# PSUM bank assignment and issue order in the linear-attention phase: keys and values of the second batch row, attention products, output projection and router

A Trainium2 kernel in raw Bass, reviewed for correctness before it was run.

## The reference

~~~python
import numpy as np
import jax
import jax.numpy as jnp
def _softmax(x, axis=-1):
    return jax.nn.softmax(x, axis=axis)
def _gelu(x):
    return jax.nn.gelu(x, approximate=True)
def _silu(x):
    return jax.nn.silu(x)
def _sigmoid(x):
    return jax.nn.sigmoid(x)
def _layernorm(x, axis=-1, eps=1e-05):
    m = jnp.mean(x, axis=axis, keepdims=True)
    v = jnp.var(x, axis=axis, keepdims=True)
    return (x - m) / jnp.sqrt(v + eps)
def _scatter_add(tgt, idx, src, axis=0):
    return tgt.at[idx].add(src)
def _segment_sum(src, seg, n):
    return jax.ops.segment_sum(src, seg, n)
kernel_name = 'mk_hybrid_d1_jaxref_r8_85cd35'
def setup_inputs(seed: int=0):
    np.random.seed(seed)
    _w = jnp.asarray
    def _L0_attn_a_setup():
        import jax, jax.numpy as jnp
        import numpy as np
        B, T, C = (4, 512, 128)
        H = 16
        D = C // H
        EPS = 1e-06
        def _phi(x):
            return jax.nn.elu(x) + 1.0
        key = jax.random.key(seed)
        k1, k2, k3 = jax.random.split(key, 3)
        x = jax.random.normal(k1, (B, T, C), dtype=jnp.float32)
        Wqkv = jax.random.normal(k2, (3 * C, C), dtype=jnp.float32) * (1.0 / np.sqrt(C))
        Wproj = jax.random.normal(k3, (C, C), dtype=jnp.float32) * (1.0 / np.sqrt(C))
        bproj = jnp.zeros((C,), dtype=jnp.float32)
        return {'x': x, 'Wqkv': Wqkv, 'Wproj': Wproj, 'bproj': bproj}
    _L0_attn_a_in = _L0_attn_a_setup()
    def _L0_attn_b_setup():
        import jax, jax.numpy as jnp
        import numpy as np
        B, L, D, H, K = (8, 256, 128, 16, 31)
        D_CONV = D // H
        EPS = 1e-06
        key = jax.random.key(seed)
        ks = jax.random.split(key, 5)
        return {'x': jax.random.normal(ks[0], (B, L, D), dtype=jnp.float32), 'W_pe': jax.random.normal(ks[1], (D_CONV, 2 * K), dtype=jnp.float32) * 0.1, 'b_pe': jnp.zeros((2 * K,), dtype=jnp.float32), 'stt_energy': jnp.ones((1, H, 1, K), dtype=jnp.float32) + 0.02 * jax.random.normal(ks[2], (1, H, 1, K), dtype=jnp.float32), 'W_fc': jax.random.normal(ks[3], (D, D), dtype=jnp.float32) / jnp.sqrt(jnp.float32(D)), 'gamma': jnp.ones((D,), dtype=jnp.float32), 'beta': jnp.zeros((D,), dtype=jnp.float32)}
    _L0_attn_b_in = _L0_attn_b_setup()
    def _L0_ffn_setup():
        import math
        import jax, jax.numpy as jnp
        import numpy as np
        D_MODEL = 128
        D_FF = 512
        E = 8
        K = 2
        CAP_FACTOR = 1.25
        CLAMP = 10000.0
        LN_EPS = 1e-05
        B, S = (2, 256)
        key = jax.random.key(seed)
        ks = jax.random.split(key, 6)
        b12 = math.sqrt(6.0 / (D_MODEL + 2 * D_FF))
        b3 = math.sqrt(6.0 / (D_FF + D_MODEL))
        br = 0.02 * math.sqrt(3.0)
        return {'x': jax.random.normal(ks[0], (B, S, D_MODEL), dtype=jnp.float32), 'ln_gamma': jnp.ones((D_MODEL,), jnp.float32), 'ln_beta': jnp.zeros((D_MODEL,), jnp.float32), 'router_w': jax.random.uniform(ks[1], (E, D_MODEL), jnp.float32, -br, br), 'w12': jax.random.uniform(ks[2], (E, 2 * D_FF, D_MODEL), jnp.float32, -b12, b12), 'w3': jax.random.uniform(ks[3], (E, D_MODEL, D_FF), jnp.float32, -b3, b3)}
    _L0_ffn_in = _L0_ffn_setup()
    _d = {'L0_attn_a_x': _L0_attn_a_in['x'], 'L0_attn_a_Wqkv': _L0_attn_a_in['Wqkv'], 'L0_attn_a_Wproj': _L0_attn_a_in['Wproj'], 'L0_attn_a_bproj': _L0_attn_a_in['bproj'], 'L0_attn_b_W_pe': _L0_attn_b_in['W_pe'], 'L0_attn_b_b_pe': _L0_attn_b_in['b_pe'], 'L0_attn_b_stt_energy': _L0_attn_b_in['stt_energy'], 'L0_attn_b_W_fc': _L0_attn_b_in['W_fc'], 'L0_attn_b_gamma': _L0_attn_b_in['gamma'], 'L0_attn_b_beta': _L0_attn_b_in['beta'], 'L0_ffn_ln_gamma': _L0_ffn_in['ln_gamma'], 'L0_ffn_ln_beta': _L0_ffn_in['ln_beta'], 'L0_ffn_router_w': _L0_ffn_in['router_w'], 'L0_ffn_w12': _L0_ffn_in['w12'], 'L0_ffn_w3': _L0_ffn_in['w3']}
    _x0 = _d['L0_attn_a_x']
    _d['L0_attn_a_x'] = jax.random.normal(jax.random.fold_in(jax.random.key(seed), 1), (2, 2048, 128), dtype=_x0.dtype)
    del _x0
    return _d
def reference(L0_attn_a_x, L0_attn_a_Wqkv, L0_attn_a_Wproj, L0_attn_a_bproj, L0_attn_b_W_pe, L0_attn_b_b_pe, L0_attn_b_stt_energy, L0_attn_b_W_fc, L0_attn_b_gamma, L0_attn_b_beta, L0_ffn_ln_gamma, L0_ffn_ln_beta, L0_ffn_router_w, L0_ffn_w12, L0_ffn_w3):
    def _L0_attn_a_ref(x, Wqkv, Wproj, bproj):
        import jax, jax.numpy as jnp
        import numpy as np
        B, T, C = (4, 512, 128)
        H = 16
        D = C // H
        EPS = 1e-06
        def _phi(x):
            return jax.nn.elu(x) + 1.0
        b, t, c = x.shape
        qkv = jnp.einsum('btc,ec->bte', x, Wqkv)
        qkv = qkv.reshape(b, t, 3, H, D)
        q, k, v = (qkv[:, :, 0], qkv[:, :, 1], qkv[:, :, 2])
        q = _phi(q)
        k = _phi(k)
        kv = jnp.einsum('bnhd,bnhm->bhdm', k, v)
        k_sum = k.sum(axis=1)
        out = jnp.einsum('bnhd,bhdm->bnhm', q, kv)
        normalizer = jnp.einsum('bnhd,bhd->bnh', q, k_sum) + EPS
        out = out / normalizer[..., None]
        out = out.reshape(b, t, c)
        out = jnp.einsum('btc,oc->bto', out, Wproj) + bproj
        return out
    def _L0_attn_b_ref(x, W_pe, b_pe, stt_energy, W_fc, gamma, beta):
        import jax, jax.numpy as jnp
        import numpy as np
        B, L, D, H, K = (8, 256, 128, 16, 31)
        D_CONV = D // H
        EPS = 1e-06
        b, l, d_model = x.shape
        d = d_model // H
        residual = x
        avg = jnp.cumsum(x, axis=1) / jnp.arange(1, l + 1, dtype=x.dtype)[None, :, None]
        ci = avg.reshape(b, l, H, d).transpose(0, 2, 1, 3).reshape(b * H, l, d)
        pc = ci @ W_pe + b_pe
        dyn, gate = (pc[..., :K], pc[..., K:])
        stt = jnp.broadcast_to(stt_energy, (b, H, 1, K)).reshape(b * H, 1, K)
        energy = stt + jax.nn.sigmoid(gate) * dyn
        w = jax.nn.softmax(energy, axis=-1)
        t_idx = jnp.arange(l)[:, None]
        k_idx = jnp.arange(K)[None, :]
        w = jnp.where(t_idx + k_idx - (K - 1) >= 0, w, jnp.zeros((), x.dtype))
        padded = jnp.pad(ci, ((0, 0), (K - 1, 0), (0, 0)))
        out = jnp.zeros((b * H, l, d), dtype=x.dtype)
        for kk in range(K):
            out = out + w[:, :, kk:kk + 1] * padded[:, kk:kk + l, :]
        conv_loc = out.reshape(b, H, l, d).transpose(0, 2, 1, 3).reshape(b, l, d_model)
        v = conv_loc @ W_fc.T + residual
        mu = jnp.mean(v, axis=-1, keepdims=True)
        var = jnp.var(v, axis=-1, keepdims=True)
        v = (v - mu) / jnp.sqrt(var + EPS) * gamma + beta
        return v
    def _L0_ffn_ref(x, ln_gamma, ln_beta, router_w, w12, w3):
        import math
        import jax, jax.numpy as jnp
        import numpy as np
        D_MODEL = 128
        D_FF = 512
        E = 8
        K = 2
        CAP_FACTOR = 1.25
        CLAMP = 10000.0
        LN_EPS = 1e-05
        B, S = (2, 256)
        Bq, Sq, D = x.shape
        T = Bq * Sq
        mu = jnp.mean(x, axis=-1, keepdims=True)
        var = jnp.mean(jnp.square(x - mu), axis=-1, keepdims=True)
        xn = (x - mu) * jax.lax.rsqrt(var + LN_EPS) * ln_gamma + ln_beta
        xf = xn.reshape(T, D)
        logits = jnp.clip(xf @ router_w.T, -CLAMP, CLAMP)
        top_v, top_i = jax.lax.top_k(logits, K)
        m = jnp.max(top_v, axis=-1, keepdims=True)
        ev = jnp.exp(top_v - m)
        top_p = ev / (jnp.sum(ev, axis=-1, keepdims=True) + 1e-12)
        Stot = T * K
        experts = top_i.reshape(-1)
        weights = top_p.reshape(-1)
        tokens = jnp.repeat(jnp.arange(T), K)
        oh = (experts[:, None] == jnp.arange(E)[None, :]).astype(jnp.int32)
        pos = jnp.take_along_axis(jnp.cumsum(oh, axis=0) - 1, experts[:, None], axis=1)[:, 0]
        C = max(1, math.ceil(T * K * CAP_FACTOR / E))
        kept = pos < C
        slot = jnp.where(kept, experts * C + pos, E * C)
        buf = jnp.zeros((E * C + 1, D), x.dtype).at[slot].set(xf[tokens])
        xb = buf[:E * C].reshape(E, C, D)
        gu = jnp.einsum('ecd,efd->ecf', xb, w12)
        g, u = jnp.split(gu, 2, axis=-1)
        h = jax.nn.silu(g) * u
        yb = jnp.einsum('ecf,edf->ecd', h, w3).reshape(E * C, D)
        ys = yb[jnp.minimum(slot, E * C - 1)] * (weights * kept.astype(weights.dtype))[:, None]
        out = jnp.zeros((T, D), x.dtype).at[tokens].add(ys)
        return out.reshape(Bq, Sq, D)
    x = L0_attn_a_x
    x = x + _L0_attn_a_ref(_layernorm(x, axis=-1), L0_attn_a_Wqkv, L0_attn_a_Wproj, L0_attn_a_bproj)
    x = x + _L0_ffn_ref(_layernorm(x, axis=-1), L0_ffn_ln_gamma, L0_ffn_ln_beta, L0_ffn_router_w, L0_ffn_w12, L0_ffn_w3)
    x = x + _L0_attn_b_ref(_layernorm(x, axis=-1), L0_attn_b_W_pe, L0_attn_b_b_pe, L0_attn_b_stt_energy, L0_attn_b_W_fc, L0_attn_b_gamma, L0_attn_b_beta)
    x = x + _L0_ffn_ref(_layernorm(x, axis=-1), L0_ffn_ln_gamma, L0_ffn_ln_beta, L0_ffn_router_w, L0_ffn_w12, L0_ffn_w3)
    return x
_drawn_inputs = setup_inputs
def setup_inputs(seed=0):
    import zlib
    import numpy as np
    out = dict(_drawn_inputs(seed))
    spreads = {'L0_attn_a_bproj': (0.0, 0.1),
     'L0_attn_b_b_pe': (0.0, 0.1),
     'L0_attn_b_gamma': (1.0, 0.2),
     'L0_attn_b_beta': (0.0, 0.1),
     'L0_ffn_ln_gamma': (1.0, 0.2),
     'L0_ffn_ln_beta': (0.0, 0.1)}
    factors = {}
    for name, (base, spread) in spreads.items():
        noise = np.random.default_rng([zlib.crc32(name.encode()), seed]).standard_normal(out[name].shape)
        drawn = base * np.exp(spread * noise) if base else spread * noise
        out[name] = jnp.asarray(drawn.astype(out[name].dtype))
    for name, factor in factors.items():
        out[name] = (out[name] * factor).astype(out[name].dtype)
    return out
~~~

## The kernel before

This version passed the check below.

Parts that the change does not touch are left out, as marked.

~~~python
import concourse.bass as bass
from concourse import mybir
from contextlib import ExitStack
P = 128
SEED = 8
def hybrid_block(nc, x, wqkvT, wprojT, bproj, wpe, bpe, stt, wfcT, gammaB, betaB,
                 gammaF, betaF, routerT, w12T, w3T, out):
    fp32, fp32r, bf16, u32 = mybir.dt.float32, mybir.dt.float32r, mybir.dt.bfloat16, mybir.dt.uint32
    ALU = mybir.AluOpType
    ACT = mybir.ActivationFunctionType
    AX = mybir.AxisListType
    B, T, C = x.shape
    E = w12T.shape[0]
    F = w3T.shape[2] * P
    H, D = 16, 8
    K = 31
    KP = 32
    NT = B * T // P
    GT = 4
    GPB = T // (GT * P)
    NG = B * GPB
    GN = GT * P
    TOPK = 2
    CAP = -(-B * T * TOPK * 5 // (4 * E))
    SLOTS = E * CAP
    CT = CAP // P
    CH = 2
    NC = CT // CH
    FT = F // P
    HALO = K - 1
    PADROW = HALO + T + 2
    GROUPS, ALL = range(GPB), range(NG)
    FAR = 65536.0
    LN_EPS, ATT_EPS, CONV_EPS, CLAMP = 1e-5, 1e-6, 1e-6, 10000.0
    slots_in = nc.dram_tensor("slots_in", (SLOTS, C), fp32, kind="Internal").ap()
    slots_to = nc.dram_tensor("slots_to", (SLOTS, C + 1), fp32, kind="Internal").ap()
    y_sent = nc.dram_tensor("y_sent", (TOPK * NT * P, C), fp32, kind="Internal").ap()
    slots_out = nc.dram_tensor("slots_out", (SLOTS, C), fp32, kind="Internal").ap()
    ci_pad = nc.dram_tensor("ci_pad", (C, B, PADROW), fp32, kind="Internal").ap()
# ... lines 40 to 45 left out
    with ExitStack() as ctx:
        def sb(name, shape, dt=fp32):
            return ctx.enter_context(nc.sbuf_tensor(name, shape, dt))
        def sem(name):
            return ctx.enter_context(nc.semaphore(name))
# ... lines 51 to 76 left out
        X = sb("X", [P, NT, C])
# ... lines 78 to 83 left out
        arena = phase.enter_context(nc.sbuf_tensor("arena", [P, 10816], fp32))
        taps = [phase.enter_context(nc.sbuf_tensor(f"taps{n}", [P, D, GN + 24], fp32)) for n in range(2)]
# ... lines 86 to 168 left out
        bank = [ctx.enter_context(nc.psum_tensor(f"bank{n}", [P, 512], fp32)) for n in range(8)]
        s = {n: sem(n) for n in (
            "zero_rows", "zero_late", "x_in", "w_att", "w_conv", "consts_pool", "consts", "chain", "rooted",
            "var_a", "rstd_a", "xn_ready", "xnT_ready", "xnT_copied", "q_ready", "k_ready", "v_ready",
            "q_negs", "k_negs", "q_exps", "k_exps", "v_copied", "q_done", "k_done", "kv_added",
            "kv_ready", "on_ready", "att_ready", "attT_ready", "attT_copied", "proj_ready", "x_attended",
            "var_r", "rstd_r", "xf_ready", "xf_copied", "ids_ready", "xfT_ready", "xfT_copied", "logits_ready",
            "hits_ready", "gap_ready", "gap_exp", "pos_ready", "scatter_ready", "routed",
            "w_high", "w_split", "xbT_ready", "xbT_copied", "xbT_high", "xbT_low", "g_ready", "u_ready", "silu_ready", "hid_ready",
            "y_ready", "y_copied", "ids_copied",
# ... lines 179 to 202 left out
        def grp(i, q, r=0):
            return i * GPB + (q + 1 + NG * r + SEED)
        def half(i, q, r, per, start=SEED):
            return i * (16 * per * GPB // 2) + 16 * per * (q // 2 + 1 + NG // 2 * r + start)
        def rows_moved(i, q, r):
            return half(i, q, r, GT * TOPK, 0)
        def tile(i, q, j):
            return i * (GPB * GT) + (GT * q + j + 1 + SEED)
        def eighth(i, q, o):
            return i * (GPB * 8) + (8 * q + o + 1 + SEED)
        def chunk(i, b, c, r):
            return i * (2 * NC) + (b * NC + c + 1 + E * NC * r + SEED)
        def unit(i, b, c, f, r):
            return i * (4 * NC) + (2 * (b * NC + c) + f + 1 + 2 * E * NC * r + SEED)
        def split(i, b, r):
            return i * 2 + (b + 1 + E * r + SEED)
        def sent_by(i):
            return i * (16 * CT)
        def by_pair(i, r, per):
            return i * (16 * per) + 16 * per * (1 + E // 2 * r + SEED)
        def key_banks(i, q):
            return 4 * (q % 2) if i == 0 else 0
        def row(g):
            return divmod(g, GPB)
        def tiles_of(t, i, q):
            return t[:, bass.ds(i * (GPB * GT) + GT * q, GT)]
        def tile_of(t, i, q, j):
            return t[:, bass.ds(i * (GPB * GT) + (GT * q + j), 1)].squeeze(1)
        def over(t, axis, n):
            t = t.unsqueeze(axis)
            shape = list(t.shape)
            shape[axis] = n
            return t.to_broadcast(shape)
        block = ctx.enter_context(nc.Block())
        @block.sync
        def _(eng):
# ... lines 239 to 242 left out
            eng.dma_start(X[:, 0:rt, :], x_v[:, 0:rt, :]).then_inc(s["x_in"], 16)
            for dst, src in ((wqkv_sb, wqkvT), (wproj_sb, wprojT), (bproj_sb, bproj),
                             (router_sb, routerT), (gammaF_sb, gammaF), (betaF_sb, betaF)):
                eng.dma_start(dst[:, :], src).then_inc(s["w_att"], 16)
# ... lines 247 to 269 left out
            def expert_io(r):
# ... lines 271 to 279 left out
                with eng.Fori(0, E // 2 - 1) as i:
                    for b in range(2):
                        if r == 0:
                            store(i, b)
                        else:
                            wait_alone(eng, s["y_copied"], chunk(i, b, NC - 1, r))
                            wait_alone(eng, s["ids_copied"], split(i, b, 0))
# ... lines 287 to 296 left out
            def load_rows(i, b, r):
                to, slots = (xb[b][:, :, 0:C], slots_in_v) if r == 0 else (xb[b][:, :, :], slots_to_v)
                eng.dma_start(to, slots[bass.ds(i * 2 + b, 1)].squeeze(0)).then_inc(xb_loaded[b], 16)
            def store(i, b):
                wait_alone(eng, s["y_copied"], chunk(i, b, NC - 1, 0))
# ... lines 302 to 304 left out
            for g in ALL:
# ... lines 306 to 308 left out
                at = HALO + GN * q
                eng.dma_start(ci_pad[:, i, at:at + GN], ci[p][:, :]).then_inc(ci_stored[p], 16)
                eng.wait_ge(ci_stored[p], half(i, q, 0, 1))
                eng.wait_ge(s["prod_ready"], eighth(i, q, 7) - 16)
# ... lines 313 to 334 left out
        def _(eng):
# ... lines 336 to 377 left out
            def shift_x(i, q):
                eng.wait_ge(s["z_ready"], grp(i, q))
                xg = tiles_of(X, i, q)
                eng.tensor_tensor(xg, xg, over(betaB_sb[:, :], 1, GT), ALU.add).then_inc(s["x_shifted"], 1)
            def scatter(i, q, r, steps=range(GT * TOPK)):
                p = q % 2
# ... lines 384 to 412 left out
            def gather(i, q, r, steps=range(GT * TOPK)):
                p = q % 2
                if steps[0] == 0:
                    eng.wait_ge(s["combined"], grp(i, q, r) - 2)
                    eng.wait_ge(s["routed"], grp(i, q, r))
                    eng.tensor_copy(gather_idx[p][:, :].rearrange("p (j k) -> p j k", k=TOPK),
                                    tiles_of(gather_at, i, q)).then_inc(s["idx_copied"], 1)
# ... lines 420 to 521 left out
        @block.scalar
        def _(eng):
            seed(eng, "xnT_copied", "q_exps", "k_exps", "v_copied", "xfT_copied", "gap_exp",
                 "xbT_copied", "silu_ready", "tanh_ready", "exp_ready",
                 "xbT_high", "xf_copied", "z_ready", "v_normed", "attT_copied", "inv_widened", "inv_copied")
            def copy_rows(i, q):
                eng.wait_ge(s["xnT_ready"], grp(i, q))
                eng.wait_ge(s["v_ready"], grp(i, q) - 2)
                eng.activation(xnT[q % 2][:, :], bank[7][:, :], ACT.Copy).then_inc(s["xnT_copied"], 1)
            def copy_v(i, q):
                eng.wait_ge(s["v_ready"], grp(i, q))
                eng.wait_ge(s["kv_added"], grp(i, q) - 2)
                eng.activation(v_one[q % 2][:, :, 0:C], bank[2 + key_banks(i, q)][:, :].rearrange("p (j c) -> p j c", c=C),
                               ACT.Copy).then_inc(s["v_copied"], 1)
            def exps(i, q):
                eng.wait_ge(s["q_negs"], grp(i, q))
                eng.wait_ge(s["q_done"], grp(i, q) - 1)
                eng.activation(q_exp[:, :], q_neg[:, :], ACT.Exp).then_inc(s["q_exps"], 1)
                eng.wait_ge(s["k_negs"], grp(i, q))
                eng.wait_ge(s["k_done"], grp(i, q) - 1)
                eng.activation(k_exp[:, :], k_neg[:, :], ACT.Exp).then_inc(s["k_exps"], 1)
            def copy_att(i, q):
                eng.wait_ge(s["attT_ready"], grp(i, q))
                eng.wait_ge(s["proj_ready"], grp(i, q) - 2)
                eng.activation(attT[q % 2][:, :], bank[5][:, :], ACT.Copy).then_inc(s["attT_copied"], 1)
            def turned(i, q, r):
                p, bk = q % 2, bank[6]
                eng.wait_ge(s["xfT_ready"], grp(i, q, r))
                eng.wait_ge(s["logits_ready"], grp(i, q, r) - 2)
                eng.activation(xfT[p][:, :], bk[:, :], ACT.Identity, scale=gammaF_sb[:, 0:1],
                               bias=betaF_sb[:, 0:1]).then_inc(s["xfT_copied"], 1)
            def gap_exp(i, q, r):
                eng.wait_ge(s["gap_ready"], grp(i, q, r))
                eng.wait_ge(s["routed"], grp(i, q, r) - 1)
                eng.activation(e_gap[:, :], gap[:, :], ACT.Exp).then_inc(s["gap_exp"], 1)
            def experts(r):
                def copy_rows(i, n):
                    q = n % 2
                    b, c = n // NC, n % NC
# ... lines 561 to 565 left out
                    eng.wait_ge(s["xbT_copied"], chunk(i, b, c, r))
                    eng.activation(xbT_parts[q][0][:, :], xbT[q][:, :], ACT.Copy).then_inc(s["xbT_high"], 1)
                def silu(i, n, f):
                    eng.wait_ge(s["g_ready"], unit(i, n // NC, n % NC, f, r))
# ... lines 570 to 572 left out
                def pair(i, last=False):
                    for n in range(2 * NC):
                        silu(i, n, 0)
                        if n + 1 < 2 * NC:
                            copy_rows(i, n + 1)
                        elif not last:
                            copy_rows(i + 1, 0)
                        silu(i, n, 1)
                copy_rows(0, 0)
                with eng.Fori(0, E // 2 - 1) as i:
                    pair(i)
                pair(E // 2 - 1, last=True)
            eng.wait_ge(s["w_att"], 16 * 6)
            copy_rows(0, 0)
            for q in GROUPS:
                copy_v(0, q)
                if q + 1 < GPB:
                    copy_rows(0, q + 1)
                exps(0, q)
            for i in range(B):
                copy_att(i, 0)
                copy_att(i, 1)
                for q in GROUPS:
                    turned(i, q, 0)
                    if q + 2 < GPB:
                        copy_att(i, q + 2)
                    if i + 1 < B:
                        copy_rows(i + 1, q)
                        copy_v(i + 1, q)
                    gap_exp(i, q, 0)
                    if i + 1 < B:
                        exps(i + 1, q)
            experts(0)
            def tanh(i, q, j):
                eng.wait_ge(s["gate_ready"], tile(i, q, j))
                eng.wait_ge(s["gated_ready"], tile(i, q, j) - 2)
                eng.activation(th[j % 2][:, :, :], bank[j % 2][:, :].rearrange("p (k h) -> p k h", h=H),
                               ACT.Tanh, scale=0.5).then_inc(s["tanh_ready"], 1)
            def exp(i, q, j):
                eng.wait_ge(s["eT_ready"], tile(i, q, j))
# ... lines 613 to 617 left out
            def widen_inverse(i, q):
                eng.wait_ge(s["inv_ready"], grp(i, q))
                eng.activation(inv_wide[:, :, :, :], over(w_inv[:, :, :], 2, D), ACT.Copy).then_inc(s["inv_widened"], 1)
            def copy_inverse(i, q):
                eng.wait_ge(s["inv_spread"], grp(i, q))
                eng.activation(z_inv[:, :], bank[7][:, :], ACT.Copy).then_inc(s["inv_copied"], 1)
            def normed(norm, to, tile_at, ready):
                for j in range(GT):
                    ins = eng.activation(to[:, j, 0:C], tile_at(j), ACT.Identity, scale=rstd[norm][:, j:j + 1],
                                         bias=shift[norm][:, j:j + 1])
                ins.then_inc(s[ready], 1)
# ... lines 629 to 639 left out
            def copy_twin(i, q):
                eng.wait_ge(s["xf_ready"], grp(i, q, 1))
                eng.activation(xf_twin[q % 2][:, :, 0:C], xf[q % 2][:, :, 0:C], ACT.Copy).then_inc(s["xf_copied"], 1)
            for g in range(-2, NG + 1):
                late, now, next_ = g - 1 in ALL, g in ALL, g + 1 in ALL
# ... lines 645 to 670 left out
        def _(eng):
            seed(eng, "var_a", "xn_ready", "q_negs", "k_negs", "q_done", "k_done", "kv_ready", "att_ready",
                 "x_attended", "var_r", "xf_ready", "hits_ready", "gap_ready", "scatter_ready", "routed",
                 "xbT_low", "hid_ready", "y_copied", "combined", "var_z", "ci_ready", "gated_ready",
                 "max_ready", "prod_ready", "inv_ready", "conv_ready", "var_v")
            class Chain:
                def __init__(self, base):
                    self.base, self.n = base, 0
                def __call__(self, ins, apart=False):
                    self.n += 1
                    ins.then_inc(s["chain"], 1)
                    (wait_alone if apart else wait)(eng, s["chain"], self.base + self.n)
            def conv_consts(chain, step):
                if step < 4:
                    part = inv_count[:, T // 4 * step:T // 4 * (step + 1)]
                    chain(eng.reciprocal(part, part))
                if step == 4:
                    chain(eng.tensor_reduce(mod_head[:, :], ident[:, :].rearrange("p (k h) -> p h k", h=H),
                                            AX.X, ALU.add))
                    for n in range(2):
# ... lines 691 to 697 left out
                if step == 6:
                    chain(eng.tensor_scalar(dyn_w[:, :, :], dyn_w[:, :, :], 0.5, None, ALU.mult))
                    chain(eng.tensor_scalar(bpe_sb[:, 0, :, :], bpe_sb[:, 0, :, :], 0.5, None, ALU.mult))
                if step > 6:
                    at = 32 * (step - 7)
                    chain(eng.tensor_copy(bpe_hi[:, :, :, :], bpe_sb[:, :, :, :]))
                    chain(eng.tensor_copy(bpe_parts[at:at + 1, :, :, :], bpe_hi[at:at + 1, :, :, :]))
                    chain(eng.tensor_tensor(bpe_sb[:, :, :, :], bpe_sb[:, :, :, :], bpe_hi[:, :, :, :], ALU.subtract))
                if step == 9:
                    eng.memset(hits_before[0][:, :], 0.0).then_inc(s["consts"], 1)
                    eng.wait_ge(s["consts"], 1)
            def moments(chain, norm, tile_at, scale, eps):
# ... lines 710 to 714 left out
                chain(ins)
                eng.tensor_scalar(neg_mean[norm][:, :], mv[norm][:, :, 0], -1.0, None, ALU.mult)
                eng.tensor_scalar(var_eps[norm][:, :], mv[norm][:, :, 1], scale, eps, ALU.mult, ALU.add)\
                   .then_inc(s[f"var_{norm}"], 1)
            def center(norm, to, tile_at):
                for j in range(GT):
                    ins = eng.tensor_scalar(to[:, j, 0:C], tile_at(j), mv[norm][:, j, 0:1], rstd[norm][:, j:j + 1],
                                            ALU.subtract, ALU.mult)
                return ins
            def key_moments(chain, i, q):
                if q == 0:
                    eng.wait_ge(s["x_in"], 16 * (i + 1))
                moments(chain, "a", lambda j: tile_of(X, i, q, j), 1.0, LN_EPS)
            def key_rows(i, q):
                eng.wait_ge(s["rstd_a"], grp(i, q))
                eng.wait_ge(s["xnT_ready"], grp(i, q) - 2)
                center("a", xn[q % 2], lambda j: tile_of(X, i, q, j)).then_inc(s["xn_ready"], 1)
            def negatives(i, q):
                at = key_banks(i, q)
                eng.wait_ge(s["q_ready"], grp(i, q))
                eng.wait_ge(s["q_exps"], grp(i, q) - 1)
                eng.tensor_scalar(q_neg[:, :], bank[at][:, :], 0.0, None, ALU.min).then_inc(s["q_negs"], 1)
                eng.wait_ge(s["k_ready"], grp(i, q))
                eng.wait_ge(s["k_exps"], grp(i, q) - 1)
                eng.tensor_scalar(k_neg[:, :], bank[at + 1][:, :], 0.0, None, ALU.min).then_inc(s["k_negs"], 1)
            def phis(i, q):
                at = key_banks(i, q)
                eng.wait_ge(s["q_exps"], grp(i, q))
                eng.wait_ge(s["on_ready"], grp(i, q) - GPB)
                eng.scalar_tensor_tensor(q_phi[:, q, :], bank[at][:, :], 0.0, q_exp[:, :], ALU.max, ALU.add)\
                   .then_inc(s["q_done"], 1)
                eng.wait_ge(s["k_exps"], grp(i, q))
                eng.wait_ge(s["kv_added"], grp(i, q) - 2)
                eng.scalar_tensor_tensor(k_phi[q % 2][:, :], bank[at + 1][:, :], 0.0, k_exp[:, :], ALU.max, ALU.add)\
                   .then_inc(s["k_done"], 1)
            def states(i):
                eng.wait_ge(s["kv_added"], grp(i, GPB - 1))
                eng.wait_ge(s["on_ready"], grp(i, GPB - 1) - GPB)
                eng.tensor_tensor(kv[:, :, :], bank[3][:, 0:C].rearrange("p (h m) -> p h m", m=D),
                                  over(same_head[:, :], 2, D), ALU.mult)
                eng.tensor_scalar(k_sum[:, :], same_head[:, :], bank[3][:, C:C + 1], None,
                                  ALU.mult).then_inc(s["kv_ready"], 1)
            def normalize(chain, i, q):
                p = q % 2
                eng.wait_ge(s["on_ready"], grp(i, q))
                chain(eng.tensor_scalar(norm_r[p][:, :, :],
                                        bank[5][:, 0:GT * H].rearrange("p (j h) -> p j h", h=H),
                                        ATT_EPS, None, ALU.add))
                chain(eng.reciprocal(norm_r[p][:, :, :], norm_r[p][:, :, :]))
                eng.wait_ge(s["attT_ready"], grp(i, q) - 2)
                eng.tensor_tensor(att[p][:, :, :].rearrange("p j (h m) -> p (j h) m", m=D),
                                  bank[4][:, :].rearrange("p (a m) -> p a m", m=D),
                                  over(norm_r[p][:, :, :].rearrange("p j h -> p (j h)"), 2, D),
                                  ALU.mult).then_inc(s["att_ready"], 1)
            def attend(i, q):
                eng.wait_ge(s["proj_ready"], grp(i, q))
                xg = tiles_of(X, i, q)
                eng.tensor_tensor(xg, bank[6][:, :].rearrange("p (j c) -> p j c", c=C), xg,
                                  ALU.add).then_inc(s["x_attended"], 1)
                wait_alone(eng, s["x_attended"], grp(i, q))
            def route_moments(chain, i, q, r):
                moments(chain, "r", lambda j: tile_of(X, i, q, j), 1.0 + LN_EPS, LN_EPS * LN_EPS)
            def route_rows(i, q):
                p, r = q % 2, 0
                eng.wait_ge(s["rstd_r"], grp(i, q, r))
                if i * GPB + q >= 2:
                    eng.wait_ge(scattered[p], rows_moved(i, q - 2, r))
                eng.wait_ge(s["xfT_ready"], grp(i, q, r) - 2)
                center("r", xf[p], lambda j: tile_of(X, i, q, j)).then_inc(s["xf_ready"], 1)
            def choose(chain, i, q, r):
                p, bk = q % 2, bank[6]
                eng.wait_ge(s["logits_ready"], grp(i, q, r))
                chain(eng.tensor_scalar(logits[:, :, :], bk[:, 0:GT * E].rearrange("p (j e) -> p j e", e=E),
                                        -CLAMP, CLAMP, ALU.max, ALU.min), apart=True)
                for j in range(GT):
                    ins = eng.max(top[:, j, :], logits[:, j, :])
                chain(ins, apart=True)
                for j in range(GT):
# ... lines 793 to 806 left out
            def place(chain, i, q, r):
# ... lines 808 to 811 left out
                chain(eng.tensor_reduce(pos[:, :, :], masked[:, :, :, :], AX.X, ALU.add))
                eng.tensor_scalar(kept[:, :, :], pos[:, :, :], float(CAP), None, ALU.is_lt)
                eng.tensor_scalar(far[:, :, :], pos[:, :, :], float(CAP), FAR, ALU.is_ge, ALU.mult)
                chain(eng.scalar_tensor_tensor(slot[:, :, :], expert[:, :, :], float(CAP), pos[:, :, :],
# ... lines 816 to 819 left out
                if r == 0:
                    chain(eng.tensor_scalar(tiles_of(gather_at, i, q), slot[:, :, :], float(SLOTS - 1), None, ALU.min))
                eng.wait_ge(s["gap_exp"], grp(i, q, r))
                chain(eng.tensor_scalar(den[:, :], e_gap[:, :], 1.0, 1e-12, ALU.add, ALU.add))
                chain(eng.reciprocal(prob[:, :, 0], den[:, :]))
                chain(eng.tensor_tensor(prob[:, :, 1], e_gap[:, :], prob[:, :, 0], ALU.mult))
                eng.tensor_tensor(tiles_of(route_w, i, q), prob[:, :, :], kept[:, :, :], ALU.mult)\
                   .then_inc(s["routed"], 1)
            def experts(r, once=None):
                def low_rows(i, n):
                    b, c, q = n // NC, n % NC, n % 2
# ... lines 831 to 952 left out
            def biggest(i, q, j):
                eng.wait_ge(s["energy_ready"], tile(i, q, j))
                eng.wait_ge(s["sub_ready"], tile(i, q, j) - 2)
                eng.tensor_reduce(e_max[j % 2][:, :], energy[j % 2][:, 0:K, :].rearrange("p k h -> p h k"),
                                  AX.X, ALU.max).then_inc(s["max_ready"], 1)
            def product(i, q, o):
                p, g, odd = q % 2, o // 2, o % 2
# ... lines 960 to 977 left out
            def v_rows(chain, i, q):
# ... lines 979 to 981 left out
                xg = tiles_of(X, i, q)
                chain(eng.tensor_tensor(xg, xg, v_hat[:, :, :], ALU.add), apart=True)
            chain = Chain(n0)
            for g in range(-2, NG + 1):
# ... lines 986 to 1040 left out
                assert chain.n == 2 * GPB, chain.n
        @block.tensor
        def _(eng):
            seed(eng, "xnT_ready", "q_ready", "k_ready", "v_ready", "kv_added", "on_ready", "proj_ready",
                 "xfT_ready", "logits_ready", "pos_ready", "xbT_ready", "g_ready", "u_ready", "y_ready",
                 "zT_ready", "gate_ready", "dyn_ready", "eT_ready", "prod_added", "norm_ready", "v_out",
                 "attT_ready", "inv_spread")
            eng.wait_ge(s["consts_pool"], 2)
            eng.wait_ge(s["w_att"], 16 * 6)
            def turn_x(i, q):
                eng.wait_ge(s["xn_ready"], grp(i, q))
                eng.wait_ge(s["xnT_copied"], grp(i, q) - 1)
                for j in range(GT):
                    mm = eng.transpose(bank[7][:, P * j:P * (j + 1)], xn[q % 2][:, j, :], ident[:, :])
                mm.then_inc(s["xnT_ready"], 1)
            def keys(i, q):
                p, at, sets = q % 2, key_banks(i, q), 2 if i == 0 else 1
                eng.wait_ge(s["xnT_copied"], grp(i, q))
                eng.wait_ge(s["q_done"], grp(i, q) - sets)
                eng.matmul(bank[at][:, :], wqkv_sb[:, 0:C], xnT[p][:, :], start=True, stop=True)\
                   .then_inc(s["q_ready"], 1)
                eng.wait_ge(s["k_done"], grp(i, q) - sets)
                eng.wait_ge(s["v_copied"], grp(i, q) - sets)
                for n, name in ((1, "k_ready"), (2, "v_ready")):
                    for j in range(GT):
                        mm = eng.matmul(bank[at + n][:, C * j:C * (j + 1)], xnT[p][:, P * j:P * (j + 1)],
                                        wqkv_sb[:, C * n:C * (n + 1)], start=True, stop=True)
                    mm.then_inc(s[name], 1)
            def add_kv(i, q):
                p = q % 2
                eng.wait_ge(s["k_done"], grp(i, q))
                eng.wait_ge(s["v_copied"], grp(i, q))
                for j in range(GT):
                    mm = eng.matmul(bank[3][:, 0:C + 1], k_phi[p][:, P * j:P * (j + 1)], v_one[p][:, j, :],
                                    start=(q == 0 and j == 0), stop=(q == GPB - 1 and j == GT - 1))
                mm.then_inc(s["kv_added"], 1)
            def query(i, q):
                p = q % 2
                if q == 0:
                    eng.wait_ge(s["kv_ready"], i + 1 + SEED)
                eng.wait_ge(s["att_ready"], grp(i, q) - 1)
                eng.wait_ge(s["attT_copied"], grp(i, q) - 1)
                for j in range(GT):
                    rows = q_phi[:, q, P * j:P * (j + 1)]
                    eng.matmul(bank[4][:, C * j:C * (j + 1)], rows, kv[:, :, :].rearrange("p h m -> p (h m)"),
                               start=True, stop=True)
                    mm = eng.matmul(bank[5][:, H * j:H * (j + 1)], rows, k_sum[:, :], start=True, stop=True)
                mm.then_inc(s["on_ready"], 1)
            def turn_att(i, q):
                p = q % 2
                eng.wait_ge(s["att_ready"], grp(i, q))
                for j in range(GT):
                    mm = eng.transpose(bank[5][:, P * j:P * (j + 1)], att[p][:, j, :], ident[:, :])
                mm.then_inc(s["attT_ready"], 1)
            def project_att(i, q):
                p = q % 2
                eng.wait_ge(s["attT_copied"], grp(i, q))
                eng.wait_ge(s["x_attended"], grp(i, q) - 1)
                eng.wait_ge(s["routed"], grp(i, q) - (1 if q == 0 else 2))
                for j in range(GT):
                    to = bank[6][:, C * j:C * (j + 1)]
                    eng.matmul(to, attT[p][:, P * j:P * (j + 1)], wproj_sb[:, :], start=True, stop=False)
                    mm = eng.matmul(to, ones_f[0:1, 0:P], bproj_sb[0:1, :], start=False, stop=True)
                mm.then_inc(s["proj_ready"], 1)
            def turn_rows(i, q, r):
                p, bk = q % 2, bank[6]
                eng.wait_ge(s["xf_ready"], grp(i, q, r))
                eng.wait_ge(s["routed"], grp(i, q, r) - 1)
                if r == 0:
                    eng.wait_ge(s["x_attended"], grp(i, min(q + 1, GPB - 1)))
                for j in range(GT):
                    mm = eng.transpose(bk[:, P * j:P * (j + 1)], xf[p][:, j, 0:C], ident[:, :])
                mm.then_inc(s["xfT_ready"], 1)
            def router(i, q, r):
                p, bk = q % 2, bank[6]
                eng.wait_ge(s["xfT_copied"], grp(i, q, r))
                for j in range(GT):
                    mm = eng.matmul(bk[:, E * j:E * (j + 1)], xfT[p][:, P * j:P * (j + 1)], router_sb[:, :],
                                    start=True, stop=True)
                mm.then_inc(s["logits_ready"], 1)
            def count(i, q, r):
                p, bk = q % 2, bank[6]
                eng.wait_ge(s["hits_ready"], grp(i, q, r))
                rows = hits[p][:, :, :].rearrange("p j e -> p (j e)")
                eng.matmul(bk[:, 0:GT * E], before[:, :], rows, start=True, stop=False, skip_group_check=True)
                for n in range(1, GT):
                    eng.matmul(bk[:, n * E:GT * E], ones[:, 0:P], rows[:, 0:(GT - n) * E],
                               start=False, stop=False, skip_group_check=True)
                eng.matmul(bk[:, 0:GT * E].rearrange("p (j e) -> p j e", e=E), ones[:, 0:P],
                           over(hits_before[p][:, :], 1, GT), start=False, stop=True,
                           skip_group_check=True).then_inc(s["pos_ready"], 1)
            def experts(r):
                def turn(i, n):
# ... lines 1134 to 1137 left out
                    for t in range(CH):
                        mm = eng.transpose(bank[q][:, P * t:P * (t + 1)], xb[b][:, CH * c + t, 0:C], ident[:, :])
                    mm.then_inc(s["xbT_ready"], 1)
                def product(to, ws, xs):
                    eng.matmul(to, ws[1], xs[0], start=True, stop=False)
                    eng.matmul(to, ws[0], xs[1], start=False, stop=False)
                    return eng.matmul(to, ws[0], xs[0], start=False, stop=True)
                def up(i, n, f):
                    b, c, q = n // NC, n % NC, n % 2
# ... lines 1147 to 1150 left out
                    eng.wait_ge(s["hid_ready"], unit(i, b, c, f, r) - 2)
                    for half_of, at, name in ((0, 2, "g_ready"), (1, 4, "u_ready")):
                        for a in range(2):
                            col = F * half_of + P * (2 * f + a)
                            mm = product(bank[at + f][:, CH * P * a:CH * P * (a + 1)],
                                         [t[:, col:col + P] for t in w12_parts[b]], [t[:, :] for t in xbT_parts[q]])
                        mm.then_inc(s[name], 1)
# ... lines 1158 to 1183 left out
                down(E // 2 - 1, 2 * NC - 1)
            turn_x(0, 0)
            for q in GROUPS:
                keys(0, q)
                if q + 1 < GPB:
                    turn_x(0, q + 1)
                if q:
                    add_kv(0, q - 1)
            add_kv(0, GPB - 1)
            for i in range(B):
                query(i, 0)
                turn_att(i, 0)
                query(i, 1)
                project_att(i, 0)
                turn_att(i, 1)
                for q in GROUPS:
                    if q + 1 < GPB:
                        project_att(i, q + 1)
                    if q + 2 < GPB:
                        query(i, q + 2)
                    turn_rows(i, q, 0)
                    if q + 2 < GPB:
                        turn_att(i, q + 2)
                    if i + 1 < B:
                        turn_x(i + 1, q)
                        keys(i + 1, q)
                    router(i, q, 0)
                    if i + 1 < B and q:
                        add_kv(i + 1, q - 1)
                    count(i, q, 0)
                if i + 1 < B:
                    add_kv(i + 1, GPB - 1)
            experts(0)
            eng.wait_ge(s["consts"], 1)
            def turn_z(i, q):
                eng.wait_ge(s["inv_copied"], grp(i, q) - 2)
                eng.wait_ge(s["z_ready"], grp(i, q))
                eng.wait_ge(s["ci_ready"], grp(i, q) - 1)
                for j in range(GT):
                    mm = eng.transpose(bank[7][:, P * j:P * (j + 1)], z[(i * GPB + q) % 3][:, j, :], ident[:, :])
                mm.then_inc(s["zT_ready"], 1)
            def logit(i, q, j):
# ... lines 1226 to 1228 left out
                eng.wait_ge(s["gated_ready"], tile(i, q, j) - 2)
                for at, w, part, name in ((0, gate_w, 1, "gate_ready"), (2, dyn_w, 0, "dyn_ready")):
                    bk = bank[at + j % 2][:, :]
                    eng.matmul(bk, ci[q % 2][:, P * j:P * (j + 1)], w[:, :, :].rearrange("p k h -> p (k h)"),
                               start=True, stop=False)
                    eng.matmul(bk, ones[:, 0:P], bpe_parts[:, part, :, :].rearrange("p k h -> p (k h)"),
                               start=False, stop=True).then_inc(s[name], 1)
            def turn_e(i, q, j):
                eng.wait_ge(s["sub_ready"], tile(i, q, j))
                eng.wait_ge(s["exp_ready"], tile(i, q, j) - 1)
                rows = e_sub[j % 2][:, :, :].rearrange("p k h -> p (k h)")
                for g in range(4):
                    mm = eng.transpose(bank[4][:, P * g:P * (g + 1)], rows[:, P * g:P * (g + 1)], ident[:, :])
                mm.then_inc(s["eT_ready"], 1)
            def weigh(i, q):
                eng.wait_ge(s["exp_ready"], tile(i, q, GT - 1))
                eng.wait_ge(s["ci_ready"], min(grp(i, q) + 1, grp(B - 1, GPB - 1)))
                for j in range(GT):
                    for g in range(4):
# ... lines 1248 to 1250 left out
            def spread(i, q):
                eng.wait_ge(s["inv_widened"], grp(i, q))
                for j in range(GT):
                    mm = eng.transpose(bank[7][:, P * j:P * (j + 1)],
                                       inv_wide[:, j, :, :].rearrange("p d h -> p (d h)"), ident[:, :])
                mm.then_inc(s["inv_spread"], 1)
            def add(i, q, o):
# ... lines 1258 to 1264 left out
            def project(i, q):
                eng.wait_ge(s["routed"], grp(i, q, 1) - 1)
                eng.matmul(bank[6][:, :], ident[:, :], z[(i * GPB + q) % 3][:, :, :].rearrange("p j c -> p (j c)"),
                           start=True, stop=False, skip_group_check=True)
                eng.wait_ge(s["conv_ready"], grp(i, q))
# ... lines 1270 to 1321 left out
def kernel(**inputs):
# ... lines 1323 to 1327 left out
    H, D, K = 16, 8, 31
# ... lines 1329 to 1332 left out
    arrays = {
# ... lines 1334 to 1337 left out
        "wpe": np.tile(a["attn_b_W_pe"], (H, 1)),
# ... lines 1339 to 1351 left out
    args = [nc.dram_tensor(n, v.shape, mb.dt.from_np(v.dtype), kind="ExternalInput").ap() for n, v in arrays.items()]
    out = nc.dram_tensor("out", a["attn_a_x"].shape, mb.dt.from_np(np.dtype("float32")), kind="ExternalOutput").ap()
# ... lines 1354 to 1357 left out
~~~

## The change

The change moves the attention output projection out of bank 6, so that projecting and routing no longer wait for each other there. Values of the second batch row share bank 7 with the transposed rows. In the last batch row the attention groups alternate between two sets of three banks, since the key banks are idle by then. Tensor and scalar work is reordered so that the next row's transposes and the router's matmuls are issued sooner.

~~~diff
--- before.py
+++ after.py
@@ -220,9 +220,13 @@
             return i * (16 * CT)
         def by_pair(i, r, per):
             return i * (16 * per) + 16 * per * (1 + E // 2 * r + SEED)
         def key_banks(i, q):
-            return 4 * (q % 2) if i == 0 else 0
+            return [bank[n] for n in ((0, 1, 7) if i else (4, 5, 6) if q % 2 else (0, 1, 2))]
+        def att_banks(i, q):
+            return [bank[n] for n in ((0, 1, 7) if i == B - 1 and q % 2 else (4, 5, 2))]
+        def att_sets(i, q):
+            return 2 if i == B - 1 and q else 1
         def row(g):
             return divmod(g, GPB)
         def tiles_of(t, i, q):
             return t[:, bass.ds(i * (GPB * GT) + GT * q, GT)]
@@ -530,9 +534,9 @@
                 eng.activation(xnT[q % 2][:, :], bank[7][:, :], ACT.Copy).then_inc(s["xnT_copied"], 1)
             def copy_v(i, q):
                 eng.wait_ge(s["v_ready"], grp(i, q))
                 eng.wait_ge(s["kv_added"], grp(i, q) - 2)
-                eng.activation(v_one[q % 2][:, :, 0:C], bank[2 + key_banks(i, q)][:, :].rearrange("p (j c) -> p j c", c=C),
+                eng.activation(v_one[q % 2][:, :, 0:C], key_banks(i, q)[2][:, :].rearrange("p (j c) -> p j c", c=C),
                                ACT.Copy).then_inc(s["v_copied"], 1)
             def exps(i, q):
                 eng.wait_ge(s["q_negs"], grp(i, q))
                 eng.wait_ge(s["q_done"], grp(i, q) - 1)
@@ -542,9 +546,9 @@
                 eng.activation(k_exp[:, :], k_neg[:, :], ACT.Exp).then_inc(s["k_exps"], 1)
             def copy_att(i, q):
                 eng.wait_ge(s["attT_ready"], grp(i, q))
                 eng.wait_ge(s["proj_ready"], grp(i, q) - 2)
-                eng.activation(attT[q % 2][:, :], bank[5][:, :], ACT.Copy).then_inc(s["attT_copied"], 1)
+                eng.activation(attT[q % 2][:, :], att_banks(i, q)[1][:, :], ACT.Copy).then_inc(s["attT_copied"], 1)
             def turned(i, q, r):
                 p, bk = q % 2, bank[6]
                 eng.wait_ge(s["xfT_ready"], grp(i, q, r))
                 eng.wait_ge(s["logits_ready"], grp(i, q, r) - 2)
@@ -593,12 +597,13 @@
                 copy_att(i, 0)
                 copy_att(i, 1)
                 for q in GROUPS:
                     turned(i, q, 0)
+                    if i + 1 < B:
+                        copy_rows(i + 1, q)
                     if q + 2 < GPB:
                         copy_att(i, q + 2)
                     if i + 1 < B:
-                        copy_rows(i + 1, q)
                         copy_v(i + 1, q)
                     gap_exp(i, q, 0)
                     if i + 1 < B:
                         exps(i + 1, q)
@@ -729,24 +734,24 @@
                 eng.wait_ge(s["rstd_a"], grp(i, q))
                 eng.wait_ge(s["xnT_ready"], grp(i, q) - 2)
                 center("a", xn[q % 2], lambda j: tile_of(X, i, q, j)).then_inc(s["xn_ready"], 1)
             def negatives(i, q):
-                at = key_banks(i, q)
+                at_q, at_k, _ = key_banks(i, q)
                 eng.wait_ge(s["q_ready"], grp(i, q))
                 eng.wait_ge(s["q_exps"], grp(i, q) - 1)
-                eng.tensor_scalar(q_neg[:, :], bank[at][:, :], 0.0, None, ALU.min).then_inc(s["q_negs"], 1)
+                eng.tensor_scalar(q_neg[:, :], at_q[:, :], 0.0, None, ALU.min).then_inc(s["q_negs"], 1)
                 eng.wait_ge(s["k_ready"], grp(i, q))
                 eng.wait_ge(s["k_exps"], grp(i, q) - 1)
-                eng.tensor_scalar(k_neg[:, :], bank[at + 1][:, :], 0.0, None, ALU.min).then_inc(s["k_negs"], 1)
+                eng.tensor_scalar(k_neg[:, :], at_k[:, :], 0.0, None, ALU.min).then_inc(s["k_negs"], 1)
             def phis(i, q):
-                at = key_banks(i, q)
+                at_q, at_k, _ = key_banks(i, q)
                 eng.wait_ge(s["q_exps"], grp(i, q))
                 eng.wait_ge(s["on_ready"], grp(i, q) - GPB)
-                eng.scalar_tensor_tensor(q_phi[:, q, :], bank[at][:, :], 0.0, q_exp[:, :], ALU.max, ALU.add)\
+                eng.scalar_tensor_tensor(q_phi[:, q, :], at_q[:, :], 0.0, q_exp[:, :], ALU.max, ALU.add)\
                    .then_inc(s["q_done"], 1)
                 eng.wait_ge(s["k_exps"], grp(i, q))
                 eng.wait_ge(s["kv_added"], grp(i, q) - 2)
-                eng.scalar_tensor_tensor(k_phi[q % 2][:, :], bank[at + 1][:, :], 0.0, k_exp[:, :], ALU.max, ALU.add)\
+                eng.scalar_tensor_tensor(k_phi[q % 2][:, :], at_k[:, :], 0.0, k_exp[:, :], ALU.max, ALU.add)\
                    .then_inc(s["k_done"], 1)
             def states(i):
                 eng.wait_ge(s["kv_added"], grp(i, GPB - 1))
                 eng.wait_ge(s["on_ready"], grp(i, GPB - 1) - GPB)
@@ -755,22 +760,23 @@
                 eng.tensor_scalar(k_sum[:, :], same_head[:, :], bank[3][:, C:C + 1], None,
                                   ALU.mult).then_inc(s["kv_ready"], 1)
             def normalize(chain, i, q):
                 p = q % 2
+                sums, norms, _ = att_banks(i, q)
                 eng.wait_ge(s["on_ready"], grp(i, q))
                 chain(eng.tensor_scalar(norm_r[p][:, :, :],
-                                        bank[5][:, 0:GT * H].rearrange("p (j h) -> p j h", h=H),
+                                        norms[:, 0:GT * H].rearrange("p (j h) -> p j h", h=H),
                                         ATT_EPS, None, ALU.add))
                 chain(eng.reciprocal(norm_r[p][:, :, :], norm_r[p][:, :, :]))
                 eng.wait_ge(s["attT_ready"], grp(i, q) - 2)
                 eng.tensor_tensor(att[p][:, :, :].rearrange("p j (h m) -> p (j h) m", m=D),
-                                  bank[4][:, :].rearrange("p (a m) -> p a m", m=D),
+                                  sums[:, :].rearrange("p (a m) -> p a m", m=D),
                                   over(norm_r[p][:, :, :].rearrange("p j h -> p (j h)"), 2, D),
                                   ALU.mult).then_inc(s["att_ready"], 1)
             def attend(i, q):
                 eng.wait_ge(s["proj_ready"], grp(i, q))
                 xg = tiles_of(X, i, q)
-                eng.tensor_tensor(xg, bank[6][:, :].rearrange("p (j c) -> p j c", c=C), xg,
+                eng.tensor_tensor(xg, att_banks(i, q)[2][:, :].rearrange("p (j c) -> p j c", c=C), xg,
                                   ALU.add).then_inc(s["x_attended"], 1)
                 wait_alone(eng, s["x_attended"], grp(i, q))
             def route_moments(chain, i, q, r):
                 moments(chain, "r", lambda j: tile_of(X, i, q, j), 1.0 + LN_EPS, LN_EPS * LN_EPS)
@@ -1049,22 +1055,24 @@
             eng.wait_ge(s["w_att"], 16 * 6)
             def turn_x(i, q):
                 eng.wait_ge(s["xn_ready"], grp(i, q))
                 eng.wait_ge(s["xnT_copied"], grp(i, q) - 1)
+                if i:
+                    eng.wait_ge(s["v_copied"], grp(i, q) - 1)
                 for j in range(GT):
                     mm = eng.transpose(bank[7][:, P * j:P * (j + 1)], xn[q % 2][:, j, :], ident[:, :])
                 mm.then_inc(s["xnT_ready"], 1)
             def keys(i, q):
                 p, at, sets = q % 2, key_banks(i, q), 2 if i == 0 else 1
                 eng.wait_ge(s["xnT_copied"], grp(i, q))
                 eng.wait_ge(s["q_done"], grp(i, q) - sets)
-                eng.matmul(bank[at][:, :], wqkv_sb[:, 0:C], xnT[p][:, :], start=True, stop=True)\
+                eng.matmul(at[0][:, :], wqkv_sb[:, 0:C], xnT[p][:, :], start=True, stop=True)\
                    .then_inc(s["q_ready"], 1)
                 eng.wait_ge(s["k_done"], grp(i, q) - sets)
                 eng.wait_ge(s["v_copied"], grp(i, q) - sets)
                 for n, name in ((1, "k_ready"), (2, "v_ready")):
                     for j in range(GT):
-                        mm = eng.matmul(bank[at + n][:, C * j:C * (j + 1)], xnT[p][:, P * j:P * (j + 1)],
+                        mm = eng.matmul(at[n][:, C * j:C * (j + 1)], xnT[p][:, P * j:P * (j + 1)],
                                         wqkv_sb[:, C * n:C * (n + 1)], start=True, stop=True)
                     mm.then_inc(s[name], 1)
             def add_kv(i, q):
                 p = q % 2
@@ -1077,38 +1085,35 @@
             def query(i, q):
                 p = q % 2
                 if q == 0:
                     eng.wait_ge(s["kv_ready"], i + 1 + SEED)
-                eng.wait_ge(s["att_ready"], grp(i, q) - 1)
-                eng.wait_ge(s["attT_copied"], grp(i, q) - 1)
+                eng.wait_ge(s["att_ready"], grp(i, q) - att_sets(i, q))
+                eng.wait_ge(s["attT_copied"], grp(i, q) - att_sets(i, q))
                 for j in range(GT):
                     rows = q_phi[:, q, P * j:P * (j + 1)]
-                    eng.matmul(bank[4][:, C * j:C * (j + 1)], rows, kv[:, :, :].rearrange("p h m -> p (h m)"),
+                    eng.matmul(att_banks(i, q)[0][:, C * j:C * (j + 1)], rows, kv[:, :, :].rearrange("p h m -> p (h m)"),
                                start=True, stop=True)
-                    mm = eng.matmul(bank[5][:, H * j:H * (j + 1)], rows, k_sum[:, :], start=True, stop=True)
+                    mm = eng.matmul(att_banks(i, q)[1][:, H * j:H * (j + 1)], rows, k_sum[:, :], start=True, stop=True)
                 mm.then_inc(s["on_ready"], 1)
             def turn_att(i, q):
                 p = q % 2
                 eng.wait_ge(s["att_ready"], grp(i, q))
                 for j in range(GT):
-                    mm = eng.transpose(bank[5][:, P * j:P * (j + 1)], att[p][:, j, :], ident[:, :])
+                    mm = eng.transpose(att_banks(i, q)[1][:, P * j:P * (j + 1)], att[p][:, j, :], ident[:, :])
                 mm.then_inc(s["attT_ready"], 1)
             def project_att(i, q):
                 p = q % 2
                 eng.wait_ge(s["attT_copied"], grp(i, q))
-                eng.wait_ge(s["x_attended"], grp(i, q) - 1)
-                eng.wait_ge(s["routed"], grp(i, q) - (1 if q == 0 else 2))
-                for j in range(GT):
-                    to = bank[6][:, C * j:C * (j + 1)]
+                eng.wait_ge(s["x_attended"], grp(i, q) - att_sets(i, q))
+                for j in range(GT):
+                    to = att_banks(i, q)[2][:, C * j:C * (j + 1)]
                     eng.matmul(to, attT[p][:, P * j:P * (j + 1)], wproj_sb[:, :], start=True, stop=False)
                     mm = eng.matmul(to, ones_f[0:1, 0:P], bproj_sb[0:1, :], start=False, stop=True)
                 mm.then_inc(s["proj_ready"], 1)
             def turn_rows(i, q, r):
                 p, bk = q % 2, bank[6]
                 eng.wait_ge(s["xf_ready"], grp(i, q, r))
                 eng.wait_ge(s["routed"], grp(i, q, r) - 1)
-                if r == 0:
-                    eng.wait_ge(s["x_attended"], grp(i, min(q + 1, GPB - 1)))
                 for j in range(GT):
                     mm = eng.transpose(bk[:, P * j:P * (j + 1)], xf[p][:, j, 0:C], ident[:, :])
                 mm.then_inc(s["xfT_ready"], 1)
             def router(i, q, r):
@@ -1201,16 +1206,17 @@
                         project_att(i, q + 1)
                     if q + 2 < GPB:
                         query(i, q + 2)
                     turn_rows(i, q, 0)
+                    if i + 1 < B:
+                        turn_x(i + 1, q)
                     if q + 2 < GPB:
                         turn_att(i, q + 2)
+                    router(i, q, 0)
                     if i + 1 < B:
-                        turn_x(i + 1, q)
                         keys(i + 1, q)
-                    router(i, q, 0)
-                    if i + 1 < B and q:
-                        add_kv(i + 1, q - 1)
+                        if q:
+                            add_kv(i + 1, q - 1)
                     count(i, q, 0)
                 if i + 1 < B:
                     add_kv(i + 1, GPB - 1)
             experts(0)
~~~

## The check

The check is the build for the chip, then a run in the instruction-level simulator with its race detector on. The run must end, and the outputs must be finite and agree with the reference within bounds. The ways it can end:

A. it passes
B. a data race: two accesses to the same memory (SBUF, PSUM or DRAM) that nothing orders, a PSUM bank conflict among them
C. a semaphore race: a wait that different increments can meet, or an increment or clear that is not ordered with a wait and can change what the wait sees
D. deadlock or hang: instructions wait on each other for ever, whether the build finds the cycle, the simulator stops, or the run times out
E. NaN or inf turns up in an output or on the way
F. wrong values: finite, but they differ from the reference by more than the check allows
G. a read of memory that was never written or still holds another tile's data, or an access out of bounds
H. the build refuses the kernel: no space, an operand or instruction that the hardware rules do not allow, or a check of the builder such as low-precision accumulation
I. the chip stops the program with an error

## The review, before the run

Sizes: B=2, GPB=4, NG=8, SEED=8, so `grp(0,q)`=9+q and `grp(1,q)`=13+q. No increment is added or removed, so every semaphore keeps its count. Only banks, waits and order change.

**Bank 7, row 1 (least trusted).** It holds the transposes of `turn_x(1,q)` and then the values of `keys(1,q)`.
- Before the values are written, `keys` waits `s["xnT_copied"], grp(i, q)`, so `copy_rows(1,q)` has read the transposes.
- Before the next transposes, `turn_x` waits `s["v_copied"], grp(i, q) - 1`. For (1,1) that is 13, the increment of `copy_v(1,0)`. For (1,0) it is 12, from (0,3).
- `project_att(1,1)` first writes bank 7 as a projection. `add_kv(1,3)` already made the tensor engine wait for `v_copied` 16.
- `project_att(1,3)` waits `x_attended` 16-2=14, which is `attend(1,1)`.

**Bank 2.** It last holds values of (0,2). `add_kv(0,3)` waits `v_copied` 12 before any projection. In row 0 each projection waits for the previous attend. For (1,0) the wait is 12, attend (0,3). For (1,2) it is 15-2=13, attend (1,0). Row 1 keys no longer touch bank 2.

**Banks 0 and 1.** `query(1,1)` follows `add_kv(1,3)` (`k_done` 16) and `kv_ready`, so the vector reads in `phis(1,3)` are past. Before the change, `query(0,0)` reused banks 4 and 5 in the same way. `query(1,3)` waits `att_ready` and `attT_copied` at 14, group (1,1).

**Banks 4 and 5.** `query(1,0)` waits 12, group (0,3), because `att_sets` is 1 at q=0. `query(1,2)` waits 13, group (1,0). `turn_att` reuses the norms bank only after `att_ready` of its own group.

**Bank 6.** It now serves only the router after the row 0 values. `turn_rows` waits `routed` of the previous group, `router` waits `xfT_copied`, and `count` waits `hits_ready`. The removed `routed` and `x_attended` waits only guarded the projection there. Values of (0,3) were copied before `add_kv(0,3)`.

**Handover to the experts.** Banks 0 and 1 are free because `project_att(1,3)` waits `attT_copied` 16 and `turn_att(1,3)` waits `att_ready` 16. Attend (1,3) has read bank 7 before `xf_ready` (1,3), because `attend` ends in `wait_alone` on the same engine. `turn_rows(1,3)` waits for `xf_ready`. Attend (1,2) and bank 2 are covered the same way.

**Deadlock.** From `turn_rows` on, trip q on the tensor engine is now `turn_rows`, `turn_x(1,q)`, `turn_att(0,q+2)`, `router`, `keys(1,q)`, `add_kv`, `count`. Scalar follows with `turned`, `copy_rows(1,q)`, `copy_att(0,q+2)`, `copy_v`, `gap_exp`, `exps`, which is a consistent order.
- The new `v_copied` wait needs `copy_v(1,q-1)`, which precedes `gap_exp(0,q-1)` on scalar. `turn_rows(0,q)` already needs that through `routed`.
- `turn_att(0,q+2)` now follows `xn_ready(1,q)`. The vector order is not shown. Nothing before `key_rows(1,q)` is likely to need `attT_ready(0,q+2)`: among its consumers are `attend(0,q+2)`, which the old order already put after `turn_x(1,q)`, and `normalize` two groups later, in row 1.
- `keys` after `router` adds only a wait for `turned(0,q)`, which scalar already runs before `copy_rows(1,q)`.

**SBUF reuse.** `xn`, `xnT`, `v_one`, `k_phi`, `att`, `attT`, `xf` and `xfT` keep their two-back waits, for example `s["proj_ready"], grp(i, q) - 2`.

**Accumulation and shapes.** The Trainium skill's PSUM page says a start clears a whole bank's written bits on the quadrants that the matmul writes. The long group keeps bank 3 alone, and each projection column group closes before the next starts. All visible users of `key_banks` take the list form. Every full-bank read has 512 columns written. Arithmetic is unchanged.

Chances: A 88%, B 5%, C 1%, D 3%, E 0.5%, F 1%, G 0.5%, H 0.7%, I 0.3%.
Forecast: A

## The result

The version passed the check.

## Why

The run ended clean with the race detector on. The visible lines show most of why. Numbers: B=2, GPB=4, SEED=8, so `grp(0,q)` is 9+q and `grp(1,q)` is 13+q.

**Bank 7 in row 1.** The tensor engine writes transposes in `turn_x(1,q)`, then values in `keys(1,q)`. Between them `keys` waits `s["xnT_copied"], grp(i, q)`, so scalar's `copy_rows(1,q)` has read the transposes. Before the next transposes `turn_x` waits `s["v_copied"], grp(i, q) - 1`, which for (1,1) is 13, the increment of `copy_v(1,0)`. That wait may be a second guard. `turn_rows(0,1)` precedes `turn_x(1,1)` and waits for `routed` of (0,0). `routed` follows `gap_exp(0,0)`, which scalar issues after `copy_v(1,0)`. A version without the new wait: not run.

**Bank 2.** It now takes projections. The values of row 1 left it: otherwise `keys(1,0)` would write it in the trip in which `project_att(0,1)` fills it. In row 0 each projection waits `s["x_attended"], grp(i, q) - att_sets(i, q)` with one set. `project_att(0,1)` waits for 9, which is `attend(0,0)`. No earlier wait of the tensor engine names that read; whether the wait for `att_ready` in `turn_att(0,1)` implies it depends on the vector engine's order, which is left out.

**Banks 4 and 5 in row 0.** `turn_att(0,0)` puts transposes in bank 5, and `query(0,1)` is the next tensor work. Its `attT_copied` wait is 10-1=9, so `copy_att(0,0)` has read them. Had `att_sets` dropped its test `i == B - 1`, the wait would be 8. That value is met by the seed, so `query(0,1)` could write bank 5 before scalar has read it. That slip is not run.

**Banks 0 and 1 in row 1.** Odd groups use them only for `i == B - 1`. `add_kv(1,3)` comes earlier on the tensor engine and waits `k_done` 16. By then `phis(1,3)`, the last reader of the keys there, has finished. Without the row test, `att_banks` would send the projection of (0,1) to bank 7, where `turn_x(1,0)` follows in the same trip.

**Bank 6.** Two waits were removed: `routed` in `project_att` and `x_attended` in `turn_rows`. Both guarded a projection that no longer lives there. What remains is the router's own order: `turn_rows` waits `routed` of the group before, `router` waits `xfT_copied`, `count` waits `hits_ready`.

**New issue order.** On the tensor engine `turn_x(1,q)` now precedes `turn_att(0,q+2)`. Scalar was changed to match, with `copy_rows(1,q)` before `copy_att(0,q+2)`. Had scalar kept `copy_att` first, it would wait for `turn_att`, which stands behind `turn_x` of the same trip. Of scalar's work the waits of `turn_x(1,q)` name only earlier copies, so on the visible waits that alone would close no cycle; it would delay `copy_rows`.

**Not settled.** The vector engine's loop is left out above, and so are some lines of the experts. That every wait there is met under the new order is shown by the run ending, not by a line. No timing is shown, so the run does not say whether the change is faster.

## On a chip

By the Trainium skill's PSUM page, two engines in one bank and 32-partition quadrant at once raise an error on the chip and can corrupt data, so the waits traced above must hold at real engine timings too. They are semaphore waits in the code and do not depend on the simulator's timing. No chip run and no timing is shown.

## The review in hindsight

The forecast was right. The deciding step was to list, per bank, each new owner with the last reader of the old one, and to put numbers on the waits: for example `project_att(1,3)` waiting for 14, and `query(1,1)` standing behind `add_kv(1,3)` with `k_done` 16. It also saw that the removed waits "only guarded the projection there", which closes the most suspicious deletion in the diff.

One real weakness is that it did not separate waits that bind from waits already implied. It named bank 7 in row 1 the least trusted place and rested it on the new `v_copied` wait. Under deadlock it then noted that `turn_rows(0,q)` "already needs that through `routed`". Taken together, these say that the place has two guards. A place with a single guard is in row 0: the `attT_copied` wait of `query(0,1)`, which depends on `att_sets` giving 1. It is not mentioned. The `x_attended` wait of `project_att(0,1)` depends on the same value and may be a single guard too, and it is covered by a general sentence.

For the order of the vector engine it said openly that the lines were not shown and argued from the consumers of `attT_ready`. Its conclusion holds, though its list of consumers is not complete: `query(0,q+3)` waits for `attT_copied` of (0,q+2) too.

## What to carry to other kernels

When a change moves data between PSUM banks, list for each bank the owners in program order and name the wait that puts the last read of one owner before the first write of the next. The Trainium skill's PSUM page tells authors to guard PSUM by bank and quadrant, not by address. Before deleting a wait because the data it guarded has left the bank, check that no other access was ordered through it. Where a wait lags by two groups, check that two sets of banks really alternate there, or name the other wait that covers the reuse. When work is reordered on one engine, check that the engines it exchanges with can still reach their matching steps.
